# The tail of the hand-synchronised expert-routing and FFN kernel: where the last tile's two half-width FFN products accumulate and how the Vector engine drains them

A Trainium2 kernel in raw Bass, reviewed for correctness before it was run.

## The reference

~~~python
import numpy as np
import jax
import jax.numpy as jnp
def _softmax(x, axis=-1):
    return jax.nn.softmax(x, axis=axis)
def _gelu(x):
    return jax.nn.gelu(x, approximate=True)
def _silu(x):
    return jax.nn.silu(x)
def _sigmoid(x):
    return jax.nn.sigmoid(x)
def _layernorm(x, axis=-1, eps=1e-05):
    m = jnp.mean(x, axis=axis, keepdims=True)
    v = jnp.var(x, axis=axis, keepdims=True)
    return (x - m) / jnp.sqrt(v + eps)
def _scatter_add(tgt, idx, src, axis=0):
    return tgt.at[idx].add(src)
def _segment_sum(src, seg, n):
    return jax.ops.segment_sum(src, seg, n)
kernel_name = 'mk_xattn_ffn_d1_seqx_r4_04f980'
def setup_inputs(seed: int=0):
    np.random.seed(seed)
    _w = jnp.asarray
    def _rec_inputs():
        import jax
        import jax.numpy as jnp
        _rk = jax.random.key(seed)
        x = -0.000125 + 0.9999 * jax.random.normal(jax.random.fold_in(_rk, 1), (4, 512, 512), jnp.float32)
        _lenS = 512 - jax.random.randint(jax.random.fold_in(_rk, 7), (4,), 0, max(1, 512 // 4) + 1, jnp.int32)
        _lenS2 = 512 - jax.random.randint(jax.random.fold_in(_rk, 8), (4,), 0, max(1, 512 // 4) + 1, jnp.int32)
        itok_BxS_13_99985 = jax.random.randint(jax.random.fold_in(_rk, 11), (4, 512), 13, 99986, jnp.int32)
        _ctx_2048P = jax.random.normal(jax.random.fold_in(_rk, 12), (4, 16, 512), jnp.float32)
        _ctx_2048c = jax.random.dirichlet(jax.random.fold_in(_rk, 512), 0.3 * jnp.ones((16,), jnp.float32), (4, 512))
        _ctx_2048t = jnp.einsum('bsk,bkd->bsd', _ctx_2048c, _ctx_2048P)
        _ctx_2048t = _ctx_2048t * jax.lax.rsqrt(jnp.mean(jnp.square(_ctx_2048t)) + 1e-12) * 0.953939
        ctx_2048 = 6.82029e-06 + 0.0200006 * (_ctx_2048t + 0.3 * jax.random.normal(jax.random.fold_in(_rk, 612), (4, 512, 512), jnp.float32))
        return (x, itok_BxS_13_99985, ctx_2048)
    x, itok_BxS_13_99985, ctx_2048 = _rec_inputs()
    def _L0_xattn_setup():
        import jax, jax.numpy as jnp
        import numpy as np
        B, S, D = (4, 1024, 512)
        E = 4
        F = 2048 // E
        VOCAB = 25000
        key = jax.random.key(seed)
        k1, k2, k3, k4, k5 = jax.random.split(key, 5)
        hidden_states = jax.random.normal(k1, (B, S, D), dtype=jnp.float32)
        token_ids = jax.random.randint(k2, (B, S), 0, VOCAB, dtype=jnp.int64)
        Wg = jax.random.normal(k3, (E, F, D), dtype=jnp.float32) * 0.02
        Wu = jax.random.normal(k4, (E, F, D), dtype=jnp.float32) * 0.02
        Wd = jax.random.normal(k5, (E, D, F), dtype=jnp.float32) * 0.02
        return {'hidden_states': hidden_states, 'token_ids': token_ids, 'Wg': Wg, 'Wu': Wu, 'Wd': Wd}
    _L0_xattn_all = _L0_xattn_setup()
    _L0_xattn_in = {k: v for k, v in _L0_xattn_all.items() if k in ()}
    del _L0_xattn_all
    def _L0_ffn_setup():
        import jax, jax.numpy as jnp
        import numpy as np
        def binarize_weight(w):
            alpha = jnp.mean(jnp.abs(w), axis=tuple(range(1, w.ndim)), keepdims=True)
            bw = jnp.where(w >= 0, 1.0, -1.0) * alpha
            return jax.lax.stop_gradient(bw - w) + w
        key = jax.random.key(seed)
        k1, k2, k3 = jax.random.split(key, 3)
        in_features, out_features = (512, 512)
        x = jax.random.normal(k1, (8, 512, in_features), dtype=jnp.float32)
        std = np.sqrt(2.0 / out_features).astype(np.float32)
        weight = jax.random.normal(k2, (out_features, in_features), dtype=jnp.float32) * std
        bias = jax.random.normal(k3, (out_features,), dtype=jnp.float32) * 0.01
        return {'x': x, 'weight': weight, 'bias': bias}
    _L0_ffn_all = _L0_ffn_setup()
    _L0_ffn_in = {k: v for k, v in _L0_ffn_all.items() if k in ('weight', 'bias')}
    del _L0_ffn_all
    return {'x': x, 'itok_BxS_13_99985': itok_BxS_13_99985, 'ctx_2048': ctx_2048, 'L0_ffn_weight': _L0_ffn_in['weight'], 'L0_ffn_bias': _L0_ffn_in['bias']}
def reference(x, itok_BxS_13_99985, ctx_2048, L0_ffn_weight, L0_ffn_bias):
    import jax
    import jax.numpy as jnp
    def _L0_xattn_ref(hidden_states, token_ids, Wg, Wu, Wd):
        import jax, jax.numpy as jnp
        import numpy as np
        B, S, D = (4, 1024, 512)
        E = 4
        F = 2048 // E
        VOCAB = 25000
        tokens_per_expert = VOCAB // E
        tid = jnp.clip(token_ids, 0, VOCAB - 1)
        expert_ids = jnp.minimum(tid // tokens_per_expert, E - 1)
        out = jnp.zeros_like(hidden_states)
        for e in range(E):
            g = jax.nn.silu(jnp.einsum('bsd,fd->bsf', hidden_states, Wg[e]))
            u = jnp.einsum('bsd,fd->bsf', hidden_states, Wu[e])
            y = jnp.einsum('bsf,df->bsd', g * u, Wd[e])
            out = jnp.where((expert_ids == e)[..., None], y, out)
        return out
    def _L0_ffn_ref(x, weight, bias):
        import jax, jax.numpy as jnp
        import numpy as np
        def binarize_weight(w):
            alpha = jnp.mean(jnp.abs(w), axis=tuple(range(1, w.ndim)), keepdims=True)
            bw = jnp.where(w >= 0, 1.0, -1.0) * alpha
            return jax.lax.stop_gradient(bw - w) + w
        bw = binarize_weight(weight)
        return jnp.einsum('bsi,oi->bso', x, bw) + bias
    x = x + _L0_xattn_ref(_layernorm(x, axis=-1), itok_BxS_13_99985, ctx_2048, ctx_2048, ctx_2048)
    x = x + _L0_ffn_ref(_layernorm(x, axis=-1), L0_ffn_weight, L0_ffn_bias)
    return x
_drawn_inputs = setup_inputs
def setup_inputs(seed=0):
    import zlib
    import numpy as np
    out = dict(_drawn_inputs(seed))
    spreads = {}
    factors = {'L0_ffn_bias': 8.0}
    for name, (base, spread) in spreads.items():
        noise = np.random.default_rng([zlib.crc32(name.encode()), seed]).standard_normal(out[name].shape)
        drawn = base * np.exp(spread * noise) if base else spread * noise
        out[name] = jnp.asarray(drawn.astype(out[name].dtype))
    for name, factor in factors.items():
        out[name] = (out[name] * factor).astype(out[name].dtype)
    return out
~~~

## The kernel before

This version failed with a data race:

~~~text
PsumBankConflict: PSUM bank conflict (core 0): DVE READ(ps_z) and the earlier PE WRITE(ps_z) both use PSUM bank 1, partitions 0-31, and nothing orders them: the earlier instruction is PE instruction #912 and engine DVE is only synchronized with PE instructions through #904. Two engines may not access one 2048-byte PSUM bank within the same 32-partition quadrant at the same time, reads included and whether or not their bytes overlap (here partitions 0-127 on PE and 0-127 on DVE): the bank is one single-ported RAM per partition and the hardware does not arbitrate. On trn2 the NEFF runs to completion and NRT reports TRAINIUM_NC_ERROR_TYPE_PSUM_COLLISION (NRT_EXEC_COMPLETED_WITH_ERR, code 1004), a colliding read can return corrupted data and a colliding Activation or DVE write is mostly dropped; measured for every pairing of a PE write, an Activation read or write and a DVE read or write in one block, clean across quadrants and across banks. Order the two with a semaphore wait, or put them on different banks. (neuron-cc's scheduler fences such pairs, in a pass concourse does not run; Tile serializes the accesses to each PSUM bank.)
Prior Instruction I-3592 :  PE Matmult out=[dt.float32@ps_z_set+256:[[512, 128], [1, 256]]] in=[dt.float32r@half_sign_set+1792:[[2048, 128], [1, 256]], dt.float32r@gT_lo_set+384:[[512, 128], [1, 128]]] start_tensor_calc=False stop_tensor_calc=True tile_size=(128, 128) tile_position=(0, 0)  update:S[s_m]++1
[cut]
~~~

~~~python
from contextlib import ExitStack
import concourse.bass as bass
from concourse import mybir
P = 128
LOG_P = 7
D = 512
KD = D // P
E = 4
VOCAB = 25000
PER_EXPERT = VOCAB // E
T = 4 * 512
NC = T // P
NT = T // P
NI = NT + E - 1
NIP = NI + 1
EPS = 1e-5
POOL_CHUNKS = 3
LAG = E + 1
LOOP_FROM, LOOP_TO = LAG + 3, NI - 3
LAST_ITEM, LAST_TILE = NI - 1, NT - 1
def xattn_ffn(nc, x, token_ids, ctx_w, weight, bias, out):
    f32, f32r, f16, i32 = mybir.dt.float32, mybir.dt.float32r, mybir.dt.float16, mybir.dt.int32
    ALU, ACT, AX = mybir.AluOpType, mybir.ActivationFunctionType, mybir.AxisListType
    ctx = ExitStack()
    with ctx:
        def sb(name, shape, dt=f32):
            return ctx.enter_context(nc.sbuf_tensor(name, shape, dt))
        def sem(name):
            return ctx.enter_context(nc.semaphore(name))
        def bank(name):
            return ctx.enter_context(nc.psum_tensor(name, [P, D], f32))
        ps_hT, ps_z, ps_gT, ps_y = bank("ps_hT"), bank("ps_z"), bank("ps_gT"), bank("ps_y")
        ps_h2T, ps_m = bank("ps_h2T"), bank("ps_m")
        ps_prep = [bank("ps_prep0"), bank("ps_prep1")]
        ps_rank, ps_chunk_sum, ps_first, ps_slot = ps_y[:, 0:E * NC], ps_m[:, 0:1], ps_h2T[:, 0:E + 1], ps_hT[:, 0:NT]
        nat = sb("nat", [P, E + 1, KD, D])
        ct_hi = sb("ct_hi", [P, E * KD * D], f32r)
        ct_lo = sb("ct_lo", [P, E * KD * D], f32r)
        half_sign = sb("half_sign", [P, KD, D], f32r)
        alpha2 = sb("alpha2", [P, D])
        bias_bc = sb("bias_bc", [P, D])
        row_abs = sb("row_abs", [P, KD])
        abs_bc = sb("abs_bc", [P, KD, P])
        ident = sb("ident", [P, P])
        ones = sb("ones", [P, P])
        before = sb("before", [P, P], f16)
        expert_before = sb("expert_before", [P, E + 1], f16)
        ones_col = sb("ones_col", [P, 2], f16)
        iota_lane = sb("iota_lane", [P, P], f16)
        iota_item = sb("iota_item", [P, NIP])
        token_no = sb("token_no", [P, NC])
        lane_no = sb("lane_no", [P, 1])
        minus_half = sb("minus_half", [P, 1])
        tid = sb("tid", [P, NC], i32)
        reached = sb("reached", [P, E + 1, NC])
        onehot = sb("onehot", [P, 2 * E, NC], f16)
        chunk_sum = sb("chunk_sum", [P, P], f16)
        rank = sb("rank", [P, E, NC])
        slot = sb("slot", [P, NC], i32)
        lane_i, tile_i = sb("lane_i", [P, NC], i32), sb("tile_i", [P, NC], i32)
        lane, tile = sb("lane", [P, NC]), sb("tile", [P, NC])
        lane_hot = sb("lane_hot", [P, NC, P], f16)
        tile_hot = sb("tile_hot", [P, NC, NT])
        tile_val = sb("tile_val", [P, NC, NT], f16)
        token_of = sb("token_of", [P, NT], i32)
        first = sb("first", [P, E + 1])
        first_i, last_i = sb("first_i", [P, E + 1], i32), sb("last_i", [P, E + 1], i32)
        first_tile, end_tile = sb("first_tile", [P, E + 1], i32), sb("end_tile", [P, E + 1], i32)
        touched = sb("touched", [P, E])
        items_of = sb("items_of", [P, E])
        item_from = sb("item_from", [P, E])
        shift = sb("shift", [P, E])
        shift_step = sb("shift_step", [P, E - 1])
        at_least_e = sb("at_least_e", [P, E - 1, NIP])
        shift_at = sb("shift_at", [P, E - 1, NIP])
        item_expert_f = sb("item_expert_f", [P, NIP])
        item_expert = sb("item_expert", [P, NIP], i32)
        item_shift = sb("item_shift", [P, NIP])
        item_tile_f = sb("item_tile_f", [P, NIP])
        past_end = sb("past_end", [P, NIP])
        item_tile = sb("item_tile", [P, NIP], i32)
        item_row = sb("item_row", [P, NIP])
        row_at_least = sb("row_at_least", [P, E, NIP])
        row_expert = sb("row_expert", [P, NIP])
        in_item = sb("in_item", [P, NIP])
        xs = sb("xs", [P, NT * D])
        bn1, bn2 = sb("bn1", [P, 6]), sb("bn2", [P, 6])
        mv1, mv2 = sb("mv1", [P, 2]), sb("mv2", [P, 2])
        var1, var2 = sb("var1", [P, 1]), sb("var2", [P, 1])
        rs1, rs2 = sb("rs1", [P, 1]), sb("rs2", [P, 1])
        rs1_in = sb("rs1_in", [P, 1])
        nm1, nm2 = sb("nm1", [P, 1]), sb("nm2", [P, 1])
        h, h2 = sb("h", [P, D]), sb("h2", [P, D])
        hT_hi, hT_lo = sb("hT_hi", [P, D], f32r), sb("hT_lo", [P, D], f32r)
        silu, gu = sb("silu", [P, D]), sb("gu", [P, D])
        gT_hi, gT_lo = sb("gT_hi", [P, D], f32r), sb("gT_lo", [P, D], f32r)
        h2T_hi, h2T_lo = sb("h2T_hi", [P, D], f32r), sb("h2T_lo", [P, D], f32r)
        scaled = sb("scaled", [P, D])
        out_rows = [sb("out_rows0", [P, D]), sb("out_rows1", [P, D])]
        out_idx = [sb("out_idx0", [P, 1], i32), sb("out_idx1", [P, 1], i32)]
        s_bn1, s_stats1 = sem("s_bn1"), sem("s_stats1")
        s_var1, s_rs1, s_rs1_in = sem("s_var1"), sem("s_rs1"), sem("s_rs1_in")
        s_const1, s_h = sem("s_const1"), sem("s_h")
        s_hT_ps, s_hT_hi, s_hT_lo = sem("s_hT_ps"), sem("s_hT_hi"), sem("s_hT_lo")
        s_z, s_silu, s_gu = sem("s_z"), sem("s_silu"), sem("s_gu")
        s_gT_ps, s_gT_hi, s_gT_lo = sem("s_gT_ps"), sem("s_gT_hi"), sem("s_gT_lo")
        s_y, s_x1 = sem("s_y"), sem("s_x1")
        s_bn2, s_stats2 = sem("s_bn2"), sem("s_stats2")
        s_var2, s_rs2 = sem("s_var2"), sem("s_rs2")
        s_const2, s_h2 = sem("s_const2"), sem("s_h2")
        s_h2T_ps, s_h2T_hi, s_h2T_lo = sem("s_h2T_ps"), sem("s_h2T_hi"), sem("s_h2T_lo")
        s_m, s_scaled, s_out, s_out_idx = sem("s_m"), sem("s_scaled"), sem("s_out"), sem("s_out_idx")
        s_xb, s_xb_last = sem("s_xb"), sem("s_xb_last")
        s_scattered = [sem("s_scattered0"), sem("s_scattered1")]
        EARLY = LOOP_FROM + 3
        s_rows = [sem(f"s_rows{j}") for j in range(EARLY)]
        s_rows_rest = sem("s_rows_rest")
        s_tid, s_bias = sem("s_tid"), sem("s_bias")
        s_nat = [sem(f"s_nat{w}") for w in range(E + 1)]
        s_ident, s_filled, s_masks, s_iotas = sem("s_ident"), sem("s_filled"), sem("s_masks"), sem("s_iotas")
        s_prep_ps, s_prep_hi, s_prep_lo = sem("s_prep_ps"), sem("s_prep_hi"), sem("s_prep_lo")
        s_row_abs, s_abs_bc, s_alpha_ps, s_alpha = sem("s_row_abs"), sem("s_abs_bc"), sem("s_alpha_ps"), sem("s_alpha")
        s_lane_hot, s_table = sem("s_lane_hot"), sem("s_table")
        s_waited = sem("s_waited")
        s_route = sem("s_route")
        s_chunk_ps, s_rank_ps, s_slot_ps = sem("s_chunk_ps"), sem("s_rank_ps"), sem("s_slot_ps")
        s_token_of, s_item_tile = sem("s_token_of"), sem("s_item_tile")
        s_item_expert, s_in_item = sem("s_item_expert"), sem("s_in_item")
        R = {name: n + 1 for n, name in enumerate((
            "ones", "reached0", "reached_end", "reached1", "reached2", "reached3", "onehot", "chunk_sum",
            "rank", "first_i", "slot", "last_i", "lane_i", "tile_i", "first", "lane", "tile", "first_tile",
            "end_tile", "lane_hot", "tile_hot", "touched", "tile_val", "items_of", "from0", "from1", "from2", "from3",
            "shift", "shift_step", "at_least", "item_expert_f", "shift_at", "item_shift", "item_tile_f",
            "past_end", "item_row", "row_at_least", "row_expert"))}
        WEIGHT = E
        PREPS = {0: 2, 1: 3, 3: WEIGHT}
        FIRST_HALF, SECOND_HALF = range(KD // 2), range(KD // 2, KD)
        COL_HALVES = (slice(0, D // 2), slice(D // 2, D))
        prep_order = [(w, k) for w in (0, 1, *PREPS.values()) for k in range(KD)]
        prep_no = {wk: n for n, wk in enumerate(prep_order)}
        prep_banks = [*ps_prep, ps_z, ps_gT, ps_y, ps_m, ps_h2T, ps_prep[0]] + 3 * [*ps_prep, ps_m, ps_h2T]
        def prep_out(n, bank):
            return max((m + 1 for m in range(n) if prep_banks[m] is bank), default=0)
        def tile_of(buf, j):
            return buf[:, bass.ds(j * D, D)]
        def fixed(i):
            return isinstance(i, int)
        def has(j, n):
            return not fixed(j) or 0 <= j < n
        def at_least(eng, s, n):
            if not fixed(n) or n > 0:
                eng.wait_ge(s, n)
        def waited(eng):
            eng.sem_inc(s_waited, 1)
        def load(eng, table, j, top):
            return eng.value_load(table[0:1, bass.ds(j, 1)], min_val=0, max_val=top)
        def iterate(eng, body):
            for i in range(0, LOOP_FROM):
                body(i)
            with eng.Fori(LOOP_FROM, LOOP_TO) as i:
                body(i)
            for i in range(LOOP_TO, LAST_ITEM):
                body(i)
        block = ctx.enter_context(nc.Block())
        @block.sync
        def _(sp):
            sp.dma_start(tid[:], token_ids.rearrange("(p c) -> p c", p=P)).then_inc(s_tid, 16)
            for w in (0, 1, 2, 3, WEIGHT):
                if w == 3:
                    sp.wait_ge(s_rows[2], 16)
                src = weight if w == WEIGHT else ctx_w[w]
                sp.dma_start(nat[:, w], src.rearrange("(b p) d -> p b d", p=P)).then_inc(s_nat[w], 16)
            sp.dma_start(bias_bc[:], bias.partition_broadcast(P)).then_inc(s_bias, 16)
        @block.gpsimd
        def _(pool):
            g = nc.gpsimd
            g.memset(before[:], 1.0).then_inc(s_filled, 1)
            g.memset(expert_before[:], 1.0).then_inc(s_filled, 1)
            g.memset(ident[:], 0.0).then_inc(s_filled, 1)
            g.memset(ones_col[:], 1.0).then_inc(s_masks, 1)
            g.memset(minus_half[:], -0.5).then_inc(s_masks, 1)
            pool.wait_ge(s_filled, 3)
            g.affine_select(out=before[:], in_=before[:], compare_op=ALU.is_gt, fill=0.0, base=0,
                            pattern=[[1, P]], channel_multiplier=-1).then_inc(s_masks, 1)
            g.affine_select(out=expert_before[:], in_=expert_before[:], compare_op=ALU.is_gt, fill=0.0, base=0,
                            pattern=[[NC, E + 1]], channel_multiplier=-1).then_inc(s_masks, 1)
            g.affine_select(out=ident[:], in_=ident[:], compare_op=ALU.not_equal, fill=1.0, base=0,
                            pattern=[[-1, P]], channel_multiplier=1).then_inc(s_ident, 1)
            for table, pattern, by_lane in ((iota_lane, [[1, P]], 0), (iota_item, [[1, NIP]], 0),
                                            (token_no, [[1, NC]], NC), (lane_no, [[1, 1]], 1)):
                g.iota(table[:], pattern=pattern, base=0, channel_multiplier=by_lane,
                       allow_small_or_imprecise_dtypes=True).then_inc(s_iotas, 1)
            def gather(j):
                pool.indirect_dma_start(
                    out=xs[:, j * D:(j + 1) * D], out_offset=None, in_=x,
                    in_offset=bass.IndirectOffsetOnAxis(ap=token_of[:, j:j + 1], axis=0))\
                    .then_inc(s_rows[j] if j < EARLY else s_rows_rest, 16)
            def power(j, mv, var, rs, s_stats, s_var, s_rs, s_used):
                at_least(pool, s_stats, j + 1)
                waited(pool)
                g.tensor_scalar(var[:], mv[:, 1:2], EPS, None, ALU.add).then_inc(s_var, 1)
                pool.wait_ge(s_var, j + 1)
                at_least(pool, s_used, j)
                g.tensor_tensor(rs[:], var[:], minus_half[:], ALU.pow).then_inc(s_rs, 1)
                pool.wait_ge(s_rs, j + 1)
                waited(pool)
            def constants1(j):
                power(j, mv1, var1, rs1, s_stats1, s_var1, s_rs1, s_h)
                g.tensor_tensor(rs1_in[:], rs1[:], in_item[:, bass.ds(j, 1)], ALU.mult).then_inc(s_rs1_in, 1)
                pool.wait_ge(s_rs1_in, j + 1)
                waited(pool)
                g.tensor_scalar(nm1[:], mv1[:, 0:1], rs1_in[:], -1.0, ALU.mult, ALU.mult).then_inc(s_const1, 1)
            def constants2(j):
                power(j, mv2, var2, rs2, s_stats2, s_var2, s_rs2, s_h2)
                g.tensor_scalar(nm2[:], mv2[:, 0:1], rs2[:], -1.0, ALU.mult, ALU.mult).then_inc(s_const2, 1)
            def add_bias(j):
                if fixed(j) and j == 0:
                    pool.wait_ge(s_bias, 16)
                at_least(pool, s_h2, j + 1)
                waited(pool)
                g.tensor_tensor(tile_of(xs, j), tile_of(xs, j), bias_bc[:], ALU.add).then_inc(s_xb, 1)
            def finish(j, half):
                if not fixed(j) or j >= 2:
                    pool.wait_ge(s_scattered[half], (j - half) * 8)
                g.tensor_copy(out_idx[half][:], token_of[:, bass.ds(j, 1)]).then_inc(s_out_idx, 1)
                if not fixed(j) or j < LAST_TILE:
                    at_least(pool, s_scaled, j + 1)
                    if fixed(j) and j == LAST_TILE - 1:
                        pool.wait_ge(s_xb_last, 1)
                    else:
                        at_least(pool, s_xb, j + 1)
                    g.tensor_tensor(out_rows[half][:], tile_of(xs, j), scaled[:], ALU.add).then_inc(s_out, 1)
                if fixed(j) and j == LAST_TILE:
                    pool.wait_ge(s_out, NT + 1)
                else:
                    pool.wait_ge(s_out, j + 1)
                pool.wait_ge(s_out_idx, j + 1)
                waited(pool)
                pool.indirect_dma_start(
                    out=out, out_offset=bass.IndirectOffsetOnAxis(ap=out_idx[half][:], axis=0),
                    in_=out_rows[half][:], in_offset=None).then_inc(s_scattered[half], 16)
            pool.wait_ge(s_route, R["tile"])
            pool.wait_ge(s_iotas, 4)
            for c in range(NC - POOL_CHUNKS, NC):
                last = g.tensor_scalar(lane_hot[:, c], iota_lane[:], lane[:, c:c + 1], None, ALU.is_equal)
            last.then_inc(s_lane_hot, 1)
            pool.wait_ge(s_token_of, 1)
            for j in range(3):
                gather(j)
            pool.wait_ge(s_in_item, 1)
            constants1(0)
            gather(3)
            constants1(1)
            gather(4)
            gather(5)
            def body(i, half):
                if has(i + 2, NI):
                    constants1(i + 2)
                if has(i - LAG - 1, NT):
                    finish(i - LAG - 1, half)
                if fixed(i):
                    for j in range(6 + i * 4, min(NT, 10 + i * 4)):
                        gather(j)
                if has(i - LAG + 1, NT):
                    constants2(i - LAG + 1)
                    add_bias(i - LAG + 1)
            for i in range(0, LOOP_FROM):
                body(i, i % 2)
            with pool.Fori(LOOP_FROM, LOOP_TO, 2) as i:
                body(i, 0)
                body(i + 1, 1)
            for i in range(LOOP_TO, LAST_ITEM):
                body(i, i % 2)
            finish(LAST_TILE - 3, 0)
            constants2(LAST_TILE - 1)
            constants2(LAST_TILE)
            finish(LAST_TILE - 2, 1)
            finish(LAST_TILE - 1, 0)
            finish(LAST_TILE, 1)
            for half in range(2):
                pool.wait_ge(s_scattered[half], 16 * (NT // 2))
        @block.scalar
        def _(act):
            a = nc.scalar
            def prep_hi(w, blocks=range(KD)):
                if w == WEIGHT:
                    return
                for k in blocks:
                    n = prep_no[w, k]
                    act.wait_ge(s_prep_ps, n + 1)
                    at = (w * KD + k) * D
                    a.activation(ct_hi[:, at:at + D], prep_banks[n][:], ACT.Copy).then_inc(s_prep_hi, 1)
            def norm1(j):
                tile = load(act, item_tile, j, NT - 1)
                at_least(act, s_const1, j + 1)
                at_least(act, s_hT_ps, j)
                a.activation(h[:], tile_of(xs, tile), ACT.Identity, bias=nm1[:], scale=rs1_in[:]).then_inc(s_h, 1)
            def make_silu(i):
                if fixed(i) and i == 0:
                    act.wait_ge(s_table, 1)
                at_least(act, s_z, i + 1)
                a.activation(silu[:], ps_z[:], ACT.Silu).then_inc(s_silu, 1)
            def make_gT_hi(i, hi):
                at_least(act, s_gT_ps, i + 1)
                a.activation(hi[:], ps_gT[:], ACT.Copy).then_inc(s_gT_hi, 1)
            def make_h2T_hi(j):
                at_least(act, s_h2T_ps, j + 1)
                at_least(act, s_m, j)
                a.activation(h2T_hi[:], ps_h2T[:], ACT.Copy).then_inc(s_h2T_hi, 1)
            def norm2(j):
                at_least(act, s_const2, j + 1)
                at_least(act, s_h2T_ps, j)
                a.activation(h2[:], tile_of(xs, j), ACT.Identity, bias=nm2[:], scale=rs2[:]).then_inc(s_h2, 1)
            def body(i):
                if has(i, NI):
                    make_silu(i)
                if has(i - LAG, NT):
                    make_h2T_hi(i - LAG)
                if has(i + 1, NI):
                    at_least(act, s_hT_ps, i + 2)
                    a.activation(hT_hi[:], ps_hT[:], ACT.Copy).then_inc(s_hT_hi, 1)
                if fixed(i) and i in PREPS:
                    prep_hi(PREPS[i])
                if has(i + 2, NI):
                    norm1(i + 2)
                if has(i, NI):
                    make_gT_hi(i, gT_hi)
                if has(i - LAG + 1, NT):
                    norm2(i - LAG + 1)
                if fixed(i) and i in (1, 2):
                    act.wait_ge(s_nat[WEIGHT], 16)
                    for b in (FIRST_HALF, SECOND_HALF)[i - 1]:
                        a.activation(silu[:], nat[:, WEIGHT, b], ACT.Abs,
                                     accum_out=row_abs[:, b:b + 1]).then_inc(s_row_abs, 1)
                        act.wait_ge(s_row_abs, b + 1)
                if fixed(i) and i == LAG - 1:
                    act.wait_ge(s_alpha_ps, 1)
                    a.activation(alpha2[:], ps_prep[1][:], ACT.Copy).then_inc(s_alpha, 1)
            act.wait_ge(s_route, R["ones"])
            a.activation(silu[:, 0:1], ones[:, 0:1], ACT.Silu).then_inc(s_table, 1)
            prep_hi(0)
            prep_hi(1, range(KD - 1))
            act.wait_ge(s_item_tile, 1)
            norm1(0)
            act.wait_ge(s_hT_ps, 1)
            a.activation(hT_hi[:], ps_hT[:], ACT.Copy).then_inc(s_hT_hi, 1)
            norm1(1)
            prep_hi(1, range(KD - 1, KD))
            iterate(act, body)
            make_silu(LAST_ITEM)
            make_h2T_hi(LAST_TILE - 2)
            make_gT_hi(LAST_ITEM, hT_hi)
            norm2(LAST_TILE - 1)
            make_h2T_hi(LAST_TILE - 1)
            norm2(LAST_TILE)
            act.wait_ge(s_h2T_ps, NT)
            act.wait_ge(s_y, LAST_ITEM)
            a.activation(gT_hi[:], ps_h2T[:], ACT.Copy).then_inc(s_h2T_hi, 1)
        @block.vector
        def _(dve):
            v = nc.vector
            def step(name, ins):
                ins.then_inc(s_route, 1)
            def after(name):
                dve.wait_ge(s_route, R[name])
            def by_item(ap, n):
                return ap.unsqueeze(1).broadcast_to([P, n, NIP])
            def by_expert(ap, n):
                return ap.unsqueeze(2).broadcast_to([P, n, NIP])
            def over_experts(ap):
                return ap.rearrange("p e t -> p t e")
            step("ones", v.memset(ones[:], 1.0))
            step("reached0", v.memset(reached[:, 0], 1.0))
            step("reached_end", v.memset(reached[:, E], 0.0))
            dve.wait_ge(s_tid, 16)
            for e in range(1, E):
                step(f"reached{e}", v.tensor_scalar(reached[:, e], tid[:], float(PER_EXPERT * e), None, ALU.is_ge))
            v.memset(onehot[:, E:2 * E], 0.0).then_inc(s_masks, 1)
            after("reached3")
            step("onehot", v.tensor_tensor(onehot[:, 0:E], reached[:, 0:E], reached[:, 1:E + 1], ALU.subtract))
            dve.wait_ge(s_chunk_ps, 1)
            step("chunk_sum", v.tensor_scalar(chunk_sum[:], ones[:], ps_chunk_sum, None, ALU.mult))
            dve.wait_ge(s_rank_ps, 1)
            step("rank", v.tensor_tensor(rank[:], ps_rank.rearrange("p (e c) -> p e c", e=E), onehot[:, 0:E],
                                         ALU.mult))
            step("first_i", v.tensor_copy(first_i[:], ps_first))
            after("rank")
            with nc.allow_low_precision(reason="whole numbers below 2^12"):
                step("slot", v.tensor_reduce(slot[:], rank[:].rearrange("p e c -> p c e"), AX.X, ALU.add))
            step("last_i", v.tensor_scalar(last_i[:], ps_first, float(P - 1), None, ALU.add))
            after("slot")
            step("lane_i", v.tensor_scalar(lane_i[:], slot[:], P - 1, None, ALU.bitwise_and))
            step("tile_i", v.tensor_scalar(tile_i[:], slot[:], LOG_P, None, ALU.logical_shift_right))
            step("first", v.tensor_copy(first[:], ps_first))
            after("tile_i")
            step("lane", v.tensor_copy(lane[:], lane_i[:]))
            step("tile", v.tensor_copy(tile[:], tile_i[:]))
            step("first_tile", v.tensor_scalar(first_tile[:], first_i[:], LOG_P, None, ALU.logical_shift_right))
            step("end_tile", v.tensor_scalar(end_tile[:], last_i[:], LOG_P, None, ALU.logical_shift_right))
            dve.wait_ge(s_iotas, 4)
            after("tile")
            for c in range(NC - POOL_CHUNKS):
                last = v.tensor_scalar(lane_hot[:, c], iota_lane[:], lane[:, c:c + 1], None, ALU.is_equal)
            step("lane_hot", last)
            step("tile_hot", v.tensor_tensor(tile_hot[:], tile[:].unsqueeze(2).broadcast_to([P, NC, NT]),
                                             iota_item[:, 0:NT].unsqueeze(1).broadcast_to([P, NC, NT]), ALU.is_equal))
            after("end_tile")
            step("touched", v.tensor_tensor(touched[:], end_tile[:, 1:E + 1], first_tile[:, 0:E], ALU.subtract))
            after("tile_hot")
            step("tile_val", v.tensor_tensor(tile_val[:], tile_hot[:],
                                             token_no[:].unsqueeze(2).broadcast_to([P, NC, NT]), ALU.mult))
            after("touched")
            step("items_of", v.tensor_scalar(items_of[:], touched[:], 1.0, None, ALU.max))
            step("from0", v.memset(item_from[:, 0:1], 0.0))
            for e in range(1, E):
                after(f"from{e - 1}")
                step(f"from{e}", v.tensor_tensor(item_from[:, e:e + 1], item_from[:, e - 1:e],
                                                 items_of[:, e - 1:e], ALU.add))
            dve.wait_ge(s_slot_ps, 1)
            v.tensor_copy(token_of[:], ps_slot).then_inc(s_token_of, 1)
            after("from3")
            step("shift", v.tensor_tensor(shift[:], first_tile[:, 0:E], item_from[:], ALU.subtract))
            after("shift")
            step("shift_step", v.tensor_tensor(shift_step[:], shift[:, 1:E], shift[:, 0:E - 1], ALU.subtract))
            step("at_least", v.tensor_tensor(at_least_e[:], by_item(iota_item[:], E - 1),
                                             by_expert(item_from[:, 1:E], E - 1), ALU.is_ge))
            after("at_least")
            step("item_expert_f", v.tensor_reduce(item_expert_f[:], over_experts(at_least_e[:]), AX.X, ALU.add))
            step("shift_at", v.tensor_tensor(shift_at[:], at_least_e[:], by_expert(shift_step[:], E - 1), ALU.mult))
            after("shift_at")
            step("item_shift", v.tensor_reduce(item_shift[:], over_experts(shift_at[:]), AX.X, ALU.add))
            v.tensor_copy(item_expert[:], item_expert_f[:]).then_inc(s_item_expert, 1)
            after("item_shift")
            step("item_tile_f", v.tensor_tensor(item_tile_f[:], item_shift[:], iota_item[:], ALU.add))
            after("item_tile_f")
            step("past_end", v.tensor_scalar(past_end[:], item_tile_f[:], float(NT), -float(NT), ALU.is_ge, ALU.mult))
            step("item_row", v.tensor_scalar(item_row[:], item_tile_f[:], float(P), lane_no[:], ALU.mult, ALU.add))
            after("past_end")
            v.tensor_tensor(item_tile[:], item_tile_f[:], past_end[:], ALU.add).then_inc(s_item_tile, 1)
            after("item_row")
            step("row_at_least", v.tensor_tensor(row_at_least[:], by_item(item_row[:], E),
                                                 by_expert(first[:, 1:E + 1], E), ALU.is_ge))
            after("row_at_least")
            step("row_expert", v.tensor_reduce(row_expert[:], over_experts(row_at_least[:]), AX.X, ALU.add))
            after("row_expert")
            v.tensor_tensor(in_item[:], row_expert[:], item_expert_f[:], ALU.is_equal).then_inc(s_in_item, 1)
            def prep_lo(w, blocks=range(KD)):
                for k in blocks:
                    n = prep_no[w, k]
                    if w == WEIGHT:
                        dve.wait_ge(s_prep_ps, n + 1)
                        v.tensor_scalar(half_sign[:, k], prep_banks[n][:], 0.0, -0.5, ALU.is_ge, ALU.add)\
                         .then_inc(s_prep_lo, 1)
                    else:
                        dve.wait_ge(s_prep_hi, n + 1)
                        at = (w * KD + k) * D
                        v.tensor_tensor(ct_lo[:, at:at + D], prep_banks[n][:], ct_hi[:, at:at + D].bitcast(f32),
                                        ALU.subtract).then_inc(s_prep_lo, 1)
            def stats1(j, tile):
                if fixed(j) and j < EARLY:
                    dve.wait_ge(s_rows[j], 16)
                at_least(dve, s_stats1, j)
                waited(dve)
                v.bn_stats(bn1[:], tile_of(xs, tile)).then_inc(s_bn1, 1)
                dve.wait_ge(s_bn1, j + 1)
                at_least(dve, s_const1, j)
                waited(dve)
                v.bn_aggr(mv1[:], bn1[:]).then_inc(s_stats1, 1)
            def rest(lo, ps, hi, s_hi, s_lo, j):
                at_least(dve, s_hi, j + 1)
                v.tensor_tensor(lo[:], ps[:], hi[:].bitcast(f32), ALU.subtract).then_inc(s_lo, 1)
            def residual(j, tile):
                at_least(dve, s_h, min(j + E, NI) if fixed(j) else j + E)
                at_least(dve, s_x1, j)
                at_least(dve, s_y, j + 1)
                v.tensor_tensor(tile_of(xs, tile), ps_y[:], tile_of(xs, tile), ALU.add).then_inc(s_x1, 1)
            def stats2(j):
                dve.wait_ge(s_x1, j + E)
                at_least(dve, s_stats2, j)
                waited(dve)
                v.bn_stats(bn2[:], tile_of(xs, j)).then_inc(s_bn2, 1)
                dve.wait_ge(s_bn2, j + 1)
                at_least(dve, s_const2, j)
                waited(dve)
                v.bn_aggr(mv2[:], bn2[:]).then_inc(s_stats2, 1)
            def scale(j):
                if fixed(j) and j == 0:
                    dve.wait_ge(s_alpha, 1)
                at_least(dve, s_m, j + 1)
                at_least(dve, s_out, j)
                v.tensor_tensor(scaled[:], ps_m[:], alpha2[:], ALU.mult).then_inc(s_scaled, 1)
            def gate(i):
                at_least(dve, s_silu, i + 1)
                at_least(dve, s_gT_ps, i)
                v.tensor_tensor(gu[:], ps_z[:], silu[:], ALU.mult).then_inc(s_gu, 1)
            def add_bias(j):
                dve.wait_ge(s_bias, 16)
                dve.wait_ge(s_h2, j + 1)
                v.tensor_tensor(tile_of(xs, j), tile_of(xs, j), bias_bc[:], ALU.add).then_inc(s_xb_last, 1)
            def body(i):
                next_tile = load(dve, item_tile, i + 3, NT - 1) if has(i + 3, NI) else None
                prev_tile = load(dve, item_tile, i - 1, NT - 1) if has(i - 1, NI) else None
                if has(i - LAG - 1, NT):
                    scale(i - LAG - 1)
                if fixed(i) and i == LAG - 1:
                    for b in range(KD):
                        dve.wait_ge(s_row_abs, b + 1)
                        v.tensor_scalar(abs_bc[:, b], ones[:], row_abs[:, b:b + 1], 2.0 / D, ALU.mult, ALU.mult)\
                         .then_inc(s_abs_bc, 1)
                if has(i, NI):
                    gate(i)
                if has(i - LAG, NT):
                    rest(h2T_lo, ps_h2T, h2T_hi, s_h2T_hi, s_h2T_lo, i - LAG)
                if has(i + 1, NI):
                    rest(hT_lo, ps_hT, hT_hi, s_hT_hi, s_hT_lo, i + 1)
                if fixed(i) and i in PREPS:
                    prep_lo(PREPS[i])
                if has(i + 3, NI):
                    stats1(i + 3, next_tile)
                if has(i - 1, NI):
                    residual(i - 1, prev_tile)
                if has(i - LAG + 1, NT):
                    stats2(i - LAG + 1)
                if has(i, NI):
                    rest(gT_lo, ps_gT, gT_hi, s_gT_hi, s_gT_lo, i)
                if fixed(i) and i == LOOP_FROM - 1:
                    dve.wait_ge(s_rows_rest, 16 * (NT - EARLY))
            prep_lo(0, range(1))
            stats1(0, 0)
            prep_lo(0, range(1, KD))
            dve.wait_ge(s_item_tile, 1)
            stats1(1, load(dve, item_tile, 1, NT - 1))
            rest(hT_lo, ps_hT, hT_hi, s_hT_hi, s_hT_lo, 0)
            prep_lo(1)
            stats1(2, load(dve, item_tile, 2, NT - 1))
            iterate(dve, body)
            tile_17, tile_18 = (load(dve, item_tile, j, NT - 1) for j in (LAST_ITEM - 1, LAST_ITEM))
            gate(LAST_ITEM)
            scale(LAST_TILE - 3)
            rest(h2T_lo, ps_h2T, h2T_hi, s_h2T_hi, s_h2T_lo, LAST_TILE - 2)
            rest(hT_lo, ps_gT, hT_hi, s_gT_hi, s_gT_lo, LAST_ITEM)
            residual(LAST_ITEM - 1, tile_17)
            stats2(LAST_TILE - 1)
            residual(LAST_ITEM, tile_18)
            stats2(LAST_TILE)
            scale(LAST_TILE - 2)
            rest(h2T_lo, ps_h2T, h2T_hi, s_h2T_hi, s_h2T_lo, LAST_TILE - 1)
            add_bias(LAST_TILE - 1)
            add_bias(LAST_TILE)
            rest(gT_lo, ps_h2T, gT_hi, s_h2T_hi, s_h2T_lo, LAST_TILE)
            scale(LAST_TILE - 1)
            half = LAST_TILE % 2
            dve.wait_ge(s_xb_last, 2)
            dve.wait_ge(s_scattered[half], 16 * (LAST_TILE // 2))
            for n, cols in enumerate(COL_HALVES):
                dve.wait_ge(s_m, NT + n)
                v.tensor_tensor(gu[:, cols], ps_z[:, cols], alpha2[:, cols], ALU.mult).then_inc(s_scaled, 1)
                dve.wait_ge(s_scaled, NT + n)
                v.tensor_tensor(out_rows[half][:, cols], xs[:, LAST_TILE * D:][:, cols], gu[:, cols], ALU.add)\
                 .then_inc(s_out, 1)
        @block.tensor
        def _(pe):
            t = nc.tensor
            pe.wait_ge(s_masks, 5)
            pe.wait_ge(s_route, R["onehot"])
            flat = onehot[:].rearrange("p e c -> p (e c)")
            t.matmul(ps_chunk_sum, flat, ones_col[:, 0:1], start=True, stop=True).then_inc(s_chunk_ps, 1)
            t.matmul(ps_rank, before[:], flat[:, 0:E * NC], start=True, stop=False)
            pe.wait_ge(s_route, R["chunk_sum"])
            t.matmul(ps_rank, chunk_sum[:], before[:, 0:E * NC], start=False, stop=True)
            t.matmul(ps_first, chunk_sum[:], expert_before[:], start=True, stop=True).then_inc(s_rank_ps, 1)
            def transpose(ps, src):
                for b in range(KD):
                    last = t.transpose(ps[:, b * P:(b + 1) * P], src(b), ident[:])
                return last
            def prep(w, blocks=range(KD)):
                pe.wait_ge(s_nat[w], 16)
                for k in blocks:
                    n = prep_no[w, k]
                    at_least(pe, s_prep_lo, prep_out(n, prep_banks[n]))
                    transpose(prep_banks[n], lambda b: nat[:, w, b, k * P:(k + 1) * P]).then_inc(s_prep_ps, 1)
            def transpose1(j):
                at_least(pe, s_h, j + 1)
                at_least(pe, s_hT_lo, j)
                transpose(ps_hT, lambda b: h[:, b * P:(b + 1) * P]).then_inc(s_hT_ps, 1)
            def transpose2(j):
                at_least(pe, s_h2, j + 1)
                at_least(pe, s_h2T_lo, j)
                transpose(ps_h2T, lambda b: h2[:, b * P:(b + 1) * P]).then_inc(s_h2T_ps, 1)
            def product(ps, hi, lo, expert):
                for k in range(KD):
                    blk = slice(k * P, (k + 1) * P)
                    c_hi = ct_hi[:, bass.ds(expert * (KD * D) + k * D, D)]
                    c_lo = ct_lo[:, bass.ds(expert * (KD * D) + k * D, D)]
                    t.matmul(ps[:], hi[:, blk], c_hi, start=(k == 0), stop=False)
                    t.matmul(ps[:], hi[:, blk], c_lo, start=False, stop=False)
                    last = t.matmul(ps[:], lo[:, blk], c_hi, start=False, stop=(k == KD - 1))
                return last
            def product1(i, expert):
                at_least(pe, s_hT_lo, i + 1)
                at_least(pe, s_gu, i)
                if fixed(i) and i < E:
                    pe.wait_ge(s_prep_lo, prep_no[i, KD - 1] + 1)
                product(ps_z, hT_hi, hT_lo, expert).then_inc(s_z, 1)
            def transpose_g(i):
                at_least(pe, s_gu, i + 1)
                at_least(pe, s_gT_lo, i)
                transpose(ps_gT, lambda b: gu[:, b * P:(b + 1) * P]).then_inc(s_gT_ps, 1)
            def product2(j, expert, hi=gT_hi, lo=gT_lo):
                at_least(pe, s_gT_lo, j + 1)
                at_least(pe, s_x1, j)
                product(ps_y, hi, lo, expert).then_inc(s_y, 1)
            def product3(ps, hi, lo, blocks=range(KD), cols=slice(0, D)):
                for k in blocks:
                    blk = slice(k * P, (k + 1) * P)
                    sign = half_sign[:, k, cols]
                    t.matmul(ps[:, cols], hi[:, blk], sign, start=(k == 0), stop=False)
                    last = t.matmul(ps[:, cols], lo[:, blk], sign, start=False, stop=(k == KD - 1))
                return last
            def start_product3(j):
                if fixed(j) and j == 0:
                    pe.wait_ge(s_prep_lo, len(prep_order))
                at_least(pe, s_h2T_lo, j + 1)
                at_least(pe, s_scaled, j)
            def body(i):
                e_now = load(pe, item_expert, i, E - 1) if has(i, NI) else None
                e_prev = load(pe, item_expert, i - 1, E - 1) if has(i - 1, NI) else None
                if has(i, NI):
                    product1(i, e_now)
                if has(i - LAG, NT):
                    transpose2(i - LAG)
                if has(i + 1, NI):
                    transpose1(i + 1)
                if fixed(i) and i in PREPS:
                    prep(PREPS[i])
                if has(i - 1, NI):
                    product2(i - 1, e_prev)
                if has(i, NI):
                    transpose_g(i)
                if fixed(i) and i == LAG - 1:
                    pe.wait_ge(s_abs_bc, KD)
                    pe.wait_ge(s_prep_lo, prep_out(len(prep_order), ps_prep[1]))
                    for b in range(KD):
                        last = t.matmul(ps_prep[1][:, b * P:(b + 1) * P], abs_bc[:, b], ident[:], start=True, stop=True)
                    last.then_inc(s_alpha_ps, 1)
                if has(i - LAG, NT) and not (fixed(i) and i == LAST_ITEM - 1):
                    start_product3(i - LAG)
                    product3(ps_m, h2T_hi, h2T_lo).then_inc(s_m, 1)
            pe.wait_ge(s_ident, 1)
            prep(0, range(KD - 1))
            pe.wait_ge(s_route, R["tile_val"])
            pe.wait_ge(s_lane_hot, 1)
            for c in range(NC):
                last = t.matmul(ps_slot, lane_hot[:, c], tile_val[:, c], start=(c == 0), stop=(c == NC - 1))
            last.then_inc(s_slot_ps, 1)
            prep(0, range(KD - 1, KD))
            prep(1, range(KD - 1))
            transpose1(0)
            prep(1, range(KD - 1, KD))
            pe.wait_ge(s_item_expert, 1)
            iterate(pe, body)
            e_17, e_18 = (load(pe, item_expert, j, E - 1) for j in (LAST_ITEM - 1, LAST_ITEM))
            product1(LAST_ITEM, e_18)
            transpose2(LAST_TILE - 2)
            start_product3(LAST_TILE - 3)
            product3(ps_m, h2T_hi, h2T_lo).then_inc(s_m, 1)
            transpose_g(LAST_ITEM)
            product2(LAST_ITEM - 1, e_17)
            product2(LAST_ITEM, e_18, hT_hi, hT_lo)
            start_product3(LAST_TILE - 2)
            product3(ps_m, h2T_hi, h2T_lo).then_inc(s_m, 1)
            transpose2(LAST_TILE - 1)
            start_product3(LAST_TILE - 1)
            product3(ps_m, h2T_hi, h2T_lo, FIRST_HALF)
            transpose2(LAST_TILE)
            product3(ps_m, h2T_hi, h2T_lo, SECOND_HALF).then_inc(s_m, 1)
            pe.wait_ge(s_h2T_lo, NT)
            for cols in COL_HALVES:
                product3(ps_z, gT_hi, gT_lo, cols=cols).then_inc(s_m, 1)
def kernel(x, itok_BxS_13_99985, ctx_2048, L0_ffn_weight, L0_ffn_bias):
    import numpy as np
    import concourse.bacc as bacc
    from concourse.bass_utils import run_bass_kernel_spmd
    given = {"x": np.ascontiguousarray(x).reshape(T, D), "token_ids": np.ascontiguousarray(itok_BxS_13_99985).reshape(T),
             "ctx_w": np.ascontiguousarray(ctx_2048), "weight": np.ascontiguousarray(L0_ffn_weight),
             "bias": np.ascontiguousarray(L0_ffn_bias)}
    nc = bacc.Bacc("TRN2", target_bir_lowering=False, num_devices=1)
    args = [nc.dram_tensor(f"in_{n}", a.shape, mybir.dt.from_np(a.dtype), kind="ExternalInput").ap()
            for n, a in given.items()]
    out = nc.dram_tensor("out_rows_dram", (T, D), mybir.dt.float32, kind="ExternalOutput").ap()
    xattn_ffn(nc, *args, out)
    r = run_bass_kernel_spmd(nc, [{f"in_{n}": a for n, a in given.items()}], core_ids=[0])
    return r.results[0]["out_rows_dram"].reshape(4, 512, D)
~~~

## The change

The last tile's FFN product is split into two column halves so that the Vector engine can scale and add the first half while TensorE still computes the second. The change gives each half its own PSUM bank: `ps_z` for columns 0-255 and `ps_gT` for columns 256-511. The drain loop follows the same pairing, so TensorE's writes and the Vector engine's reads overlap without sharing a bank.

~~~diff
--- before.py
+++ after.py
@@ -551,11 +551,11 @@
             scale(LAST_TILE - 1)
             half = LAST_TILE % 2
             dve.wait_ge(s_xb_last, 2)
             dve.wait_ge(s_scattered[half], 16 * (LAST_TILE // 2))
-            for n, cols in enumerate(COL_HALVES):
+            for n, (ps, cols) in enumerate(zip((ps_z, ps_gT), COL_HALVES)):
                 dve.wait_ge(s_m, NT + n)
-                v.tensor_tensor(gu[:, cols], ps_z[:, cols], alpha2[:, cols], ALU.mult).then_inc(s_scaled, 1)
+                v.tensor_tensor(gu[:, cols], ps[:, cols], alpha2[:, cols], ALU.mult).then_inc(s_scaled, 1)
                 dve.wait_ge(s_scaled, NT + n)
                 v.tensor_tensor(out_rows[half][:, cols], xs[:, LAST_TILE * D:][:, cols], gu[:, cols], ALU.add)\
                  .then_inc(s_out, 1)
         @block.tensor
@@ -674,10 +674,10 @@
             product3(ps_m, h2T_hi, h2T_lo, FIRST_HALF)
             transpose2(LAST_TILE)
             product3(ps_m, h2T_hi, h2T_lo, SECOND_HALF).then_inc(s_m, 1)
             pe.wait_ge(s_h2T_lo, NT)
-            for cols in COL_HALVES:
-                product3(ps_z, gT_hi, gT_lo, cols=cols).then_inc(s_m, 1)
+            for ps, cols in zip((ps_z, ps_gT), COL_HALVES):
+                product3(ps, gT_hi, gT_lo, cols=cols).then_inc(s_m, 1)
 def kernel(x, itok_BxS_13_99985, ctx_2048, L0_ffn_weight, L0_ffn_bias):
     import numpy as np
     import concourse.bacc as bacc
     from concourse.bass_utils import run_bass_kernel_spmd
~~~

## The check

The check is the build for the chip, then a run in the instruction-level simulator with its race detector on. The run must end, and the outputs must be finite and agree with the reference within bounds. The ways it can end:

A. it passes
B. a data race: two accesses to the same memory (SBUF, PSUM or DRAM) that nothing orders, a PSUM bank conflict among them
C. a semaphore race: a wait that different increments can meet, or an increment or clear that is not ordered with a wait and can change what the wait sees
D. deadlock or hang: instructions wait on each other for ever, whether the build finds the cycle, the simulator stops, or the run times out
E. NaN or inf turns up in an output or on the way
F. wrong values: finite, but they differ from the reference by more than the check allows
G. a read of memory that was never written or still holds another tile's data, or an access out of bounds
H. the build refuses the kernel: no space, an operand or instruction that the hardware rules do not allow, or a check of the builder such as low-precision accumulation
I. the chip stops the program with an error

## The review, before the run

Constants: NT = 16, NI = 19, LAG = 5, LAST_TILE = 15, LAST_ITEM = 18.

**The reported conflict.** DVE read `ps_z` columns 0-255 after `s_m` >= 16 while PE wrote columns 256-511 of the same bank. The PSUM page of the Trainium skill makes bank and quadrant the unit of conflict, so disjoint columns did not help. The second product now writes `ps_gT`, and DVE reads that bank only after `s_m` >= 17. This pair is closed.

**Is `ps_gT` free?** Its last writer is `transpose_g(LAST_ITEM)`. Its last readers are `make_gT_hi(LAST_ITEM, hT_hi)` on ACT and `rest(hT_lo, ps_gT, hT_hi, s_gT_hi, s_gT_lo, LAST_ITEM)` on DVE. The DVE read waits for ACT through `s_gT_hi`. PE waits `s_gT_lo` >= 19 inside `product2(LAST_ITEM, ...)`: 18 increments come from the bodies and one from the tail. Safe.

**Is `ps_z` free?** `gate(18)` reads it after `s_silu`, and `transpose_g(18)` waits `s_gu` >= 19. Safe.

**Accumulation.** Each half starts its own group with `start=(k == 0)` in its own bank, and DVE reads only the columns written. Safe.

**`s_m`.** The bodies give 12 increments (j = 0..11, with i = 17 skipped). The tail adds tiles 12, 13 and 14, which makes 15, and the halves make 16 and 17. `wait_ge(s_m, NT + n)` matches, and PE is the only incrementer.

**`s_scaled`.** DVE alone increments it: 15 from `scale`, then 16 and 17. Safe.

**Operands.** `gT_hi` is overwritten after `s_y` >= 18, and `gT_lo` after `residual(17)`. `gu` is reused after `s_gT_ps` >= 19, seen through `s_gT_hi`. Safe.

**`out_rows[1]`.** DVE waits `s_scattered[1]` >= 16*7 = 112, which is the scatter of tile 13. Safe.

**`s_masks`.** Pool adds four and DVE one, but its only wait asks for all five. Safe.

**`s_out`.** This semaphore has two incrementers and deserves the least trust. Pool adds one per tile for j = 0..14, which is 15. DVE adds two in the tail loop.

The final wait `pool.wait_ge(s_out, NT + 1)` asks for all 17 and is sound. The wait in `finish(14)`, `pool.wait_ge(s_out, j + 1)`, asks for 15. It is meant to see Pool's own add into `out_rows[0]`.

DVE's first tail increment must therefore come after Pool's fifteenth. The last `s_out` wait on DVE is in `scale(14)`: `at_least(dve, s_out, j)` with j = 14. After that DVE waits on `s_xb_last` (its own), `s_scattered[1]` >= 112 (tile 13), `s_m`, and its own `s_scaled`. None of these follows Pool's tile-14 add.

A `scale(15)` would have waited for `s_out` >= 15. The tail writes `gu` instead of `scaled` and omits that wait.

So 14 Pool increments plus one DVE increment can meet the wait for 15. Pool would then issue the tile-14 scatter while `out_rows[0]` is still being written. Both sides are released by `scale(14)`. Pool runs one 512-wide two-input add, while DVE runs two 256-wide operations once `s_m` and the scatter allow. The margin is about a microsecond or less, and no wait enforces it.

The bias adds show the safe arrangement: DVE's adds use `s_xb_last`, apart from Pool's `s_xb`. The earlier PSUM report arose at the DVE read, before DVE's first `s_out` increment, so it could hide this problem. The change does not touch `s_out`.

**Deadlock.** Every tail wait has enough increments, and no cycle was found.

**Numerics and build.** The half signs of ±0.5 times `alpha2` = 2·mean|w| are consistent with the reference. The high and low splits are unchanged, and the new slices are legal 256-column operands.

Chances: A 0.24, B 0.09, C 0.60, D 0.02, E 0.01, F 0.02, G 0.01, H 0.005, I 0.005.

Forecast: C

## The result

The version failed with a semaphore race.

~~~text
SemaphoreRace: Pool (I-559) waits for semaphore $129 s_out >= 15, which can be met by Pool (I-556) (incremented it to 15) and also by DVE (I-1855) (incremented it to 16): on hardware the wait may pass after either.
~~~

## The repair

A later version passed the same check. Against the failing version:

~~~diff
--- before.py
+++ after.py
@@ -110,7 +110,7 @@
         s_const2, s_h2 = sem("s_const2"), sem("s_h2")
         s_h2T_ps, s_h2T_hi, s_h2T_lo = sem("s_h2T_ps"), sem("s_h2T_hi"), sem("s_h2T_lo")
         s_m, s_scaled, s_out, s_out_idx = sem("s_m"), sem("s_scaled"), sem("s_out"), sem("s_out_idx")
-        s_xb, s_xb_last = sem("s_xb"), sem("s_xb_last")
+        s_xb, s_xb_last, s_out_last = sem("s_xb"), sem("s_xb_last"), sem("s_out_last")
         s_scattered = [sem("s_scattered0"), sem("s_scattered1")]
         EARLY = LOOP_FROM + 3
         s_rows = [sem(f"s_rows{j}") for j in range(EARLY)]
@@ -231,7 +231,7 @@
                         at_least(pool, s_xb, j + 1)
                     g.tensor_tensor(out_rows[half][:], tile_of(xs, j), scaled[:], ALU.add).then_inc(s_out, 1)
                 if fixed(j) and j == LAST_TILE:
-                    pool.wait_ge(s_out, NT + 1)
+                    pool.wait_ge(s_out_last, 2)
                 else:
                     pool.wait_ge(s_out, j + 1)
                 pool.wait_ge(s_out_idx, j + 1)
@@ -557,7 +557,7 @@
                 v.tensor_tensor(gu[:, cols], ps[:, cols], alpha2[:, cols], ALU.mult).then_inc(s_scaled, 1)
                 dve.wait_ge(s_scaled, NT + n)
                 v.tensor_tensor(out_rows[half][:, cols], xs[:, LAST_TILE * D:][:, cols], gu[:, cols], ALU.add)\
-                 .then_inc(s_out, 1)
+                 .then_inc(s_out_last, 1)
         @block.tensor
         def _(pe):
             t = nc.tensor
~~~

## Which parts matter

Each of these was run through the same check:

- only the part of the repair at lines 113 to 113 (from `s_xb, s_xb_last = sem("s_xb"), sem("s_xb_last")`) of the failing version: failed with a semaphore race, as before
- the repair without its part at lines 234 to 234 (from `pool.wait_ge(s_out, NT + 1)`) of the failing version: deadlocked ("DeadlockException: Deadlock detected! / simulate(): machine quiescent with 5 timeline(s) still parked — deadlock: /   core 0 I-3599: parked on SemWait { wait: SyncWait { sync_type: semaphore, id: 97, ant_name: Some("barrier_Pool_Activation_PE_DVE_SP_release"), wait_mode: sem_ge_imm, wait_value: Some(1), wait_reg: None }, receive_overhead_ns: 4 }")
- the repair without its part at lines 560 to 560 (from `.then_inc(s_out, 1)`) of the failing version: failed with a semaphore race, as before

## Why

The fault is that one semaphore, `s_out`, counts work from two engines, and one wait in the middle of the count means only one of them.

Pool increments `s_out` once for each of tiles 0 to 14, in `finish`: `g.tensor_tensor(out_rows[half][:], tile_of(xs, j), scaled[:], ALU.add).then_inc(s_out, 1)`. That is 15 increments. Tile 15 is skipped there by `j < LAST_TILE`. DVE adds two more in its tail loop, one per column half, through `.then_inc(s_out, 1)`.

In `finish(LAST_TILE - 1, 0)`, j is 14, and `pool.wait_ge(s_out, j + 1)` asks for 15. Its purpose is that Pool's own add into `out_rows[0]` has completed before the scatter is issued. This is the only wait on `s_out` for 15, so it is the one the tool names.

Before its first tail increment, DVE passes these waits:
- `scale(LAST_TILE - 1)` waits for `s_out` >= 14, among others.
- `dve.wait_ge(s_xb_last, 2)` counts DVE's own increments.
- `dve.wait_ge(s_scattered[half], 16 * (LAST_TILE // 2))` asks for 112 on `s_scattered[1]`, which is tile 13's scatter.
- `s_m` >= 16 comes from PE, and `s_scaled` >= 16 is DVE's own.

None of these follows Pool's add for tile 14. So 14 increments by Pool and one by DVE can also make 15. In the reported run Pool's came first (to 15) and DVE's second (to 16). The checker objects because nothing fixes that order.

The other waits on `s_out` are sound. The wait for 14 in `finish(13)` precedes tile 13's scatter in Pool's order, and DVE's first increment waits for that scatter. The wait for `NT + 1` = 17 needs all 15 + 2 increments.

The PSUM change neither caused nor touched this; the same `s_out` lines stand in the version before. That version's report fits the read for the first column half. DVE was synchronised through PE #904 and the conflicting write was #912, eight matmuls later, which is one `product3` half. That read precedes DVE's first `s_out` increment, which would explain why this race was not reported then. The new report does not mention PSUM.

The repair gives DVE's two increments a semaphore of their own. Line 560 moves them to `s_out_last`, which takes the foreign increments out of `s_out`; without this part the race stays. Line 234 makes `finish(15)` wait for `s_out_last` >= 2, which covers both halves. Line 113 creates the semaphore and alone changes nothing.

Line 234 is needed because of the move. Without it, `finish(15)` on Pool still asks for 17 on `s_out`. All 15 increments come earlier in Pool's own code, and DVE's two now go elsewhere, so nothing can raise the count further. That run deadlocked. The printed part shows only a timeline parked on the release barrier; that Pool is the one stuck follows from the count.

This is a cure, not a silencing. `s_out` now has one incrementer, so 15 can only mean Pool's fifteenth add. Tile 15's scatter still waits for both DVE adds.

Without line 560 the wait for `s_out_last` >= 2 would have no incrementer at all; that run reported the race, not a hang.

Left open are whether any simulated run ever passed the wait early, and how wide the window is.

## On a chip

By the code, if DVE's increment comes first, Pool's wait can pass while its add into `out_rows[0]` is unfinished, and no wait then orders tile 14's scatter after that add; whether rows that still hold tile 12's result would go to tile 14's places is not shown. The GPSIMD page of the Trainium skill says that an instruction's completion holds back only what waits on its semaphore, so program order on Pool is no substitute. No chip run is shown, and how often the order would turn is not known.

## The review in hindsight

The forecast was right and named the wait, both incrementers and the value that the tool then reported. The deciding step was to refuse the total as proof. The review found the final wait for 17 sound, then took the intermediate wait for 15 and listed every DVE wait after `scale(14)` to see whether one followed Pool's tile-14 add. It also saw that the earlier PSUM report could hide this race.

Its timing remarks are weaker. "Both sides are released by `scale(14)`" leaves out that Pool's `finish(14)` first waits `pool.wait_ge(s_scattered[half], (j - half) * 8)`, which is 112 on `s_scattered[0]`, tile 12's scatter. DVE for its part waits for tile 13's, as the review says. "The margin is about a microsecond or less" compares operation lengths, but the start times it would also need are not shown. The verdict did not need it, since the missing order is enough.

It also did not say why the wait for 14 in `finish(13)` is safe, which the wait on tile 13's scatter would have shown.

## What to carry to other kernels

When two engines increment one semaphore, check each wait below the full total: list the waits that the other engine passes before each increment that the wait is not meant to count, and see whether one follows the increment that is meant. Where none does, give the other engine its own semaphore, and change the total wait together with the increments; here moving only the increments deadlocked. The changed waits must still cover what the total covered: here `finish(15)` could drop `s_out` because Pool had already waited for 15 in `finish(14)`. A report that stops a run at one conflict says nothing about waits that come later in the same tail.
